# A change to a kernel

A Trainium2 kernel in raw Bass. Each change is traced through the code before it is run; then its result is given, and at the end why.

## The inputs

The reference program's inputs, by name, type and shape:

~~~text
dense_ctx: float32 [1024, 16]
ids: int32 [1024, 32]
tbl_0: float32 [1250, 64]
tbl_1: float32 [12500, 64]
tbl_2: float32 [12500, 64]
tbl_3: float32 [125000, 64]
tbl_4: float32 [125000, 64]
tbl_5: float32 [12500, 64]
tbl_6: float32 [125000, 64]
tbl_7: float32 [1250, 64]
tbl_8: float32 [1000, 64]
tbl_9: float32 [12500, 64]
tbl_10: float32 [1000, 64]
tbl_11: float32 [12500, 64]
tbl_12: float32 [1250, 64]
tbl_13: float32 [1000, 64]
tbl_14: float32 [12500, 64]
tbl_15: float32 [1250, 64]
tbl_16: float32 [1000, 64]
tbl_17: float32 [12500, 64]
tbl_18: float32 [1000, 64]
tbl_19: float32 [1250, 64]
tbl_20: float32 [1250, 64]
tbl_21: float32 [1000, 64]
tbl_22: float32 [1000, 64]
tbl_23: float32 [12500, 64]
tbl_24: float32 [1000, 64]
tbl_25: float32 [1250, 64]
tbl_26: float32 [1250, 64]
tbl_27: float32 [1250, 64]
tbl_28: float32 [1000, 64]
tbl_29: float32 [1000, 64]
tbl_30: float32 [1000, 64]
tbl_31: float32 [1000, 64]
W_top1: float32 [208, 512]
b_top1: float32 [512]
W_top2: float32 [512, 256]
b_top2: float32 [256]
W_top3: float32 [256, 1]
L0_rec_W1: float32 [128, 1024]
L0_rec_b1: float32 [128]
L0_rec_W2: float32 [128, 2048]
L0_rec_b2: float32 [128]
~~~

## The kernel

This version passes the check below.

~~~python
import concourse.bass as bass
from concourse import mybir
from contextlib import ExitStack
B = 1024
F = 32
D = 64
O = 128
H = 64
DENSE = 16
HID1, HID2 = 512, 256
M1, M2 = HID1 // 128, HID2 // 128
P = 128
CB = 8
N = CB * D
CHUNKS = B // CB
PAIRS = CHUNKS // 2
BT = B // P
GS = P // F
PAIR_GATHERS = 2 * CB // GS
ROW = B * D + 1024
SH = P // F
HALF = F // 2
REM = 2 * HALF
K1 = HALF // SH
K2 = F // SH - K1
A2 = H // F
T_NEAR = A2 * K1
T_SPLIT = T_NEAR + K2
U = 6
def build_dlrm(nc, a):
    fp32 = mybir.dt.float32
    fp32r = mybir.dt.float32r
    i32 = mybir.dt.int32
    ALU = mybir.AluOpType
    ACT = mybir.ActivationFunctionType
    ctx = ExitStack()
    with ctx:
        def sb(name, shape, dt=fp32):
            return ctx.enter_context(nc.sbuf_tensor(name, shape, dt))
        def ps(name, shape):
            return ctx.enter_context(nc.psum_tensor(name, shape, fp32))
        def sem(name):
            return ctx.enter_context(nc.semaphore(name))
        emb = nc.dram_tensor("emb_rows", [2 * F, ROW], fp32, kind="Internal")
        ids_n = sb("ids_n", [PAIRS, GS, PAIR_GATHERS, F], i32)
        ids_f = sb("ids_f", [PAIRS, PAIR_GATHERS, F * GS])
        table_row = sb("table_row", [P, 1])
        idx_all = sb("idx_all", [P, PAIR_GATHERS, PAIRS], i32)
        idx = [sb(f"idx_{s}", [P, PAIR_GATHERS], i32) for s in range(3)]
        gathered = [sb(f"gathered_{s}", [P, PAIR_GATHERS, D]) for s in range(3)]
        ident = sb("ident", [P, P])
        bias1 = sb("bias1", [P, 1])
        bias2 = sb("bias2", [P, 1])
        w1T = sb("w1T", [P, K1, O])
        w1remT = sb("w1remT", [3 * REM, 2, O], fp32r)
        w2T = sb("w2T", [P, K2, O])
        w2hi = sb("w2hi", [P, T_SPLIT, O], fp32r)
        w2lo = sb("w2lo", [P, T_SPLIT, O], fp32r)
        w16hi = sb("w16hi", [P, HALF], fp32r)
        h0 = [sb(f"h0_{s}", [P, N]) for s in range(2)]
        near = [sb(f"near_{s}", [P, K1, N]) for s in range(3)]
        far = [sb(f"far_{s}", [P, K2, N]) for s in range(2)]
        rem_a = sb("rem_a", [REM, N])
        rem_b = sb("rem_b", [REM, N])
        rem_prod = sb("rem_prod", [REM, N])
        rem_parts = sb("rem_parts", [3 * REM, N], fp32r)
        prod1 = sb("prod1", [P, K1, N])
        x1 = sb("x1", [H, N])
        x1rep = sb("x1rep", [P, A2, N])
        pnear = sb("pnear", [P, A2, K1, N])
        pfar = sb("pfar", [P, A2, K2, N])
        phi = sb("phi", [P, T_SPLIT, N], fp32r)
        plo = sb("plo", [P, T_SPLIT, N], fp32r)
        z1 = sb("z1", [P, B])
        z2 = sb("z2", [P, B])
        dense_n = sb("dense_n", [P, BT, DENSE])
        wt1a = sb("wt1a", [P, HID1])
        wt1b = sb("wt1b", [P, HID1])
        wt2 = sb("wt2", [P, HID1 // P, HID2])
        wt3 = sb("wt3", [P, HID2 // P])
        bt1 = sb("bt1", [P, HID1 // P])
        bt2 = sb("bt2", [P, HID2 // P])
        y = sb("y", [1, B])
        acc1 = [ps(f"acc1_{s}", [P, N]) for s in range(2)]
        acc2 = [ps(f"acc2_{s}", [P, N]) for s in range(2)]
        x1p = [ps(f"x1p_{s}", [P, A2 * N]) for s in range(2)]
        tp = [x1p[1][:, h * N:(h + 1) * N] for h in range(2)]
        top_acc = [acc1[0], acc1[1], x1p[0][:, 0:N], x1p[0][:, N:2 * N]]
        w1n = near[2][:, 0:2, :].rearrange("o a n -> o (a n)")
        w1rem = [near[2][:, 2, 3 * REM * u:3 * REM * (u + 1)] for u in range(2)]
        w2n = far[1][:, :, :].rearrange("o a n -> o (a n)")
        w1wide = prod1[:, :, :].rearrange("o a n -> o (a n)")
        w2wide = pnear[:, :, :, :].rearrange("o a k n -> o (a k n)")
        w2staged = pfar[:, 0, :, :]
        w1staged = pfar[:, 1, 0, :]
        hid1 = [near[2][:, :, :], near[0][:, :, :]]
        hid2 = [prod1[:, 2 * h:2 * h + 2, :] for h in range(2)]
        w1_in = sem("w1_in")
        w2_in = sem("w2_in")
        small_in = sem("small_in")
        top_in = sem("top_in")
        ids_in = sem("ids_in")
        ids_float = sem("ids_float")
        ids_turned = sem("ids_turned")
        idx_all_ready = sem("idx_all_ready")
        idx_ready = sem("idx_ready")
        lookups_begun = sem("lookups_begun")
        rows_gathered = [sem(f"rows_gathered_{s}") for s in range(3)]
        emb_stored = sem("emb_stored")
        top_zero = sem("top_zero")
        ident_zero = sem("ident_zero")
        ident_ready = sem("ident_ready")
        w1_step = sem("w1_step")
        w1_staged = sem("w1_staged")
        w1_second = sem("w1_second")
        w2_wide = sem("w2_wide")
        w2_second = sem("w2_second")
        far_staged = sem("far_staged")
        near_staged = sem("near_staged")
        part_hi = sem("part_hi")
        p1_first = sem("p1_first")
        tp_filled = sem("tp_filled")
        tp_copied = sem("tp_copied")
        near_in = [sem(f"near_in_{s}") for s in range(3)]
        far_in = [sem(f"far_in_{s}") for s in range(2)]
        x1rep_in = sem("x1rep_in")
        x1p_ready = sem("x1p_ready")
        rem_in = sem("rem_in")
        rem_prod_ready = sem("rem_prod_ready")
        rem_hi_ready = sem("rem_hi_ready")
        rem_lo_ready = sem("rem_lo_ready")
        stores_begun = sem("stores_begun")
        copies_begun = sem("copies_begun")
        p1_ready = sem("p1_ready")
        pnear_ready = sem("pnear_ready")
        pfar_ready = sem("pfar_ready")
        hi_near_ready = sem("hi_near_ready")
        hi_far_ready = sem("hi_far_ready")
        lo_near_ready = sem("lo_near_ready")
        lo_far_ready = sem("lo_far_ready")
        hi_near_used = sem("hi_near_used")
        far_used = sem("far_used")
        lo_used = sem("lo_used")
        acc1_ready = sem("acc1_ready")
        acc2_ready = sem("acc2_ready")
        x1_ready = sem("x1_ready")
        z1_ready = sem("z1_ready")
        z2_ready = sem("z2_ready")
        dense_placed = sem("dense_placed")
        top_mm = sem("top_mm")
        top_ready = sem("top_ready")
        y_mm = sem("y_mm")
        y_ready = sem("y_ready")
        y_stored = sem("y_stored")
        GATHERS = 16 * PAIR_GATHERS
        STORES = 16 * 2
        LOADS = 16 * (1 + K1)
        SMALL_DMAS = 3
        TOP_DMAS = 7
        def diagonals(wide, shift, row0=0):
            base = wide[:, 64 * row0 + shift:64 * row0 + shift + 1]
            return bass.AP(base.tensor, base.offset, [list(base.ap[0]), [SH, K1], [65, F], [1, SH]])
        def in_tiles(staged):
            return staged.rearrange("o (k i q) -> o k i q", k=K1, i=F)
        def columns(staged):
            return [staged[:, k * P:(k + 1) * P] for k in range(K1)]
        def flat(t):
            return t.rearrange("p k o -> p (k o)")
        W1_TURN = (columns(w1staged), P)
        REM_TURN = (w1rem, 3 * REM)
        FAR_TURNS = [(columns(w2staged[:, h, :]), P) for h in range(A2)]
        NEAR_TURNS = [(columns(w2staged[:, A2 + h, :]), P) for h in range(A2)]
        DENSE_TURNS = [([dense_n[:, 4 * h + t, :] for t in range(4)], DENSE) for h in range(2)]
        N_TURNS = 2 + len(FAR_TURNS) + len(NEAR_TURNS) + len(DENSE_TURNS)
        TOP_ORDER = [*range(0, M1), *range(2 * M1, 2 * M1 + M2), *range(M1, 2 * M1), *range(2 * M1 + M2, 2 * M1 + 2 * M2)]
        TOP_ACC = {n: top_acc[t % len(top_acc)] for t, n in enumerate(TOP_ORDER)}
        def software_pipeline(eng, step):
            for c in range(U):
                step(c, 0, c, c)
            turns = CHUNKS // U - 1
            with eng.Fori(1, turns) as turn:
                for u in range(U):
                    step(turn * U + u, turn, u, None)
            for c in range(turns * U, CHUNKS):
                step(c, c // U, c % U, c)
        def within(at, ahead):
            return at is None or at + ahead < CHUNKS
        def begun(at):
            return at is None or at > 0
        block = ctx.enter_context(nc.Block())
        @block.gpsimd
        def _(pool):
            nc.gpsimd.memset(ident[:, :], 0.0).then_inc(ident_zero, 1)
            pool.wait_ge(ident_zero, 1)
            nc.gpsimd.affine_select(out=ident[:, :], in_=ident[:, :], compare_op=ALU.not_equal, fill=1.0,
                                    base=0, pattern=[[-1, P]], channel_multiplier=1).then_inc(ident_ready, 1)
            nc.gpsimd.memset(wt1a[0:H, :], 0.0)
            nc.gpsimd.memset(z1[0:H, :], 0.0).then_inc(top_zero, 1)
            pool.wait_ge(idx_all_ready, 1)
            def place_idx(pair, s):
                nc.gpsimd.tensor_copy(idx[s][:, :].unsqueeze(2), idx_all[:, :, bass.ds(pair, 1)]).then_inc(idx_ready, 1)
                pool.wait_ge(idx_ready, pair + 1)
                pool.sem_inc(lookups_begun, 1)
            def gather(g, s):
                nc.gpsimd.indirect_dma_start(
                    out=gathered[s][:, g, :], out_offset=None, in_=a["tables"],
                    in_offset=bass.IndirectOffsetOnAxis(ap=idx[s][:, g:g + 1], axis=0)).then_inc(rows_gathered[s], 16)
            def remainder_products(pair):
                pool.wait_ge(rem_in, 32 * pair + 32)
                pool.wait_ge(rem_lo_ready, pair)
                nc.gpsimd.tensor_tensor(rem_prod[:, :], rem_a[:, :], rem_b[:, :], ALU.mult).then_inc(rem_prod_ready, 1)
            for pair in range(3):
                place_idx(pair, pair)
                for g in range(PAIR_GATHERS):
                    gather(g, pair)
            def step(c, turn, u, at):
                pair, odd = turn * (U // 2) + u // 2, u % 2
                if within(at, 2):
                    pool.wait_ge(acc1_ready, c + 2)
                    pool.wait_ge(near_in[(u + 2) % 3], LOADS * (turn * (U // 3)) + LOADS * ((u + 2) // 3 + 1))
                    nc.gpsimd.tensor_tensor(prod1[:, :, :], near[(u + 2) % 3][:, :, :],
                                            h0[odd][:, :].unsqueeze(1).to_broadcast([P, K1, N]), ALU.mult
                                            ).then_inc(p1_ready, 1)
                if odd and within(at, 3):
                    remainder_products(pair + 2)
                if not odd and within(at, 2):
                    pool.wait_ge(rem_hi_ready, pair + 2)
                    pool.wait_ge(p1_ready, c + 3)
                    nc.gpsimd.tensor_tensor(rem_parts[2 * REM:3 * REM, :], rem_prod[:, :],
                                            rem_parts[0:REM, :].bitcast(fp32), ALU.subtract).then_inc(rem_lo_ready, 1)
                    pool.wait_ge(rem_lo_ready, pair + 2)
                if within(at, 7 - odd):
                    if not odd:
                        pool.wait_ge(emb_stored, STORES * pair + STORES)
                        place_idx(pair + 3, u // 2)
                    for g in range(2 * odd, 2 * odd + 2):
                        gather(g, u // 2)
            remainder_products(1)
            software_pipeline(pool, step)
        @block.sync
        def _(sp):
            sp.dma_start(ids_n[:, :, :, :], a["ids"].rearrange("(r q g) f -> r q g f", q=GS, g=PAIR_GATHERS)
                         ).then_inc(ids_in, 16)
            sp.dma_start(table_row[:, :], a["table_rows"]).then_inc(ids_in, 16)
            sp.dma_start(w1n, a["L0_rec_W1"]).then_inc(w1_in, 16)
            sp.dma_start(w2n, a["L0_rec_W2"]).then_inc(w2_in, 16)
            sp.dma_start(bias1[:, :], a["L0_rec_b1"].rearrange("(p one) -> p one", one=1)).then_inc(small_in, 16)
            sp.dma_start(bias2[:, :], a["L0_rec_b2"].rearrange("(p one) -> p one", one=1)).then_inc(small_in, 16)
            sp.dma_start(dense_n[:, :, :], a["dense_ctx"].rearrange("(t p) c -> p t c", p=P)).then_inc(small_in, 16)
            def load_near(col, s2, s3):
                sp.dma_start(h0[s2][:, :], bass.AP(emb, col, [[ROW, F], [0, SH], [1, N]])).then_inc(near_in[s3], 16)
                for k in range(K1):
                    src = bass.AP(emb, SH * k * ROW + col, [[ROW, F], [ROW, SH], [1, N]])
                    sp.dma_start(near[s3][:, k, :], src).then_inc(near_in[s3], 16)
            def load_far(col, s):
                for k in range(K2):
                    src = bass.AP(emb, SH * (K1 + k) * ROW + col, [[ROW, F], [ROW, SH], [1, N]])
                    sp.dma_start(far[s][:, k, :], src).then_inc(far_in[s], 16)
            def load_rem(col):
                for t, f0 in ((rem_a, 0), (rem_b, HALF)):
                    src = bass.AP(emb, f0 * ROW + col, [[ROW, HALF], [N, 2], [1, N]])
                    sp.dma_start(t[:, :], src).then_inc(rem_in, 16)
            def replicate_x1():
                for h in range(A2):
                    src = x1[F * h:F * (h + 1), :].unsqueeze(1).to_broadcast([F, SH, N])
                    sp.dma_start(x1rep[:, h, :], src).then_inc(x1rep_in, 16)
            def store_rows(pair, s, fills):
                sp.wait_ge(rows_gathered[s], GATHERS * fills)
                sp.sem_inc(stores_begun, 1)
                for f0 in (0, F):
                    dst = bass.AP(emb, f0 * ROW + pair * (2 * N), [[ROW, F], [PAIR_GATHERS * D, GS], [1, PAIR_GATHERS * D]])
                    sp.dma_start(dst, gathered[s][:, :, :]).then_inc(emb_stored, 16)
            store_rows(0, 0, 1)
            sp.wait_ge(emb_stored, STORES)
            load_near(0, 0, 0)
            load_rem(0)
            load_near(N, 1, 1)
            store_rows(1, 1, 1)
            load_far(0, 0)
            sp.wait_ge(x1_ready, 1)
            replicate_x1()
            sp.wait_ge(emb_stored, 2 * STORES)
            sp.wait_ge(tp_copied, 2)
            sp.wait_ge(p1_ready, 1)
            load_near(2 * N, 0, 2)
            sp.wait_ge(rem_prod_ready, 1)
            load_rem(2 * N)
            sp.wait_ge(w2_wide, 1)
            sp.wait_ge(w2_second, 1)
            load_far(N, 1)
            def load_top():
                sp.wait_ge(top_zero, 1)
                sp.dma_start(wt1a[0:DENSE, :], a["W_top1"][2 * O - H:2 * O - H + DENSE, :]).then_inc(top_in, 16)
                sp.dma_start(wt1a[H:P, :], a["W_top1"][0:O - H, :]).then_inc(top_in, 16)
                sp.dma_start(wt1b[:, :], a["W_top1"][O - H:2 * O - H, :]).then_inc(top_in, 16)
                sp.dma_start(wt2[:, :, :], a["W_top2"].rearrange("(k p) n -> p k n", p=P)).then_inc(top_in, 16)
                with nc.allow_non_contiguous_dma(reason="short columns of biases"):
                    sp.dma_start(wt3[:, :], a["W_top3"].rearrange("(k p) one -> p (k one)", p=P)).then_inc(top_in, 16)
                    sp.dma_start(bt1[:, :], a["b_top1"].rearrange("(k p) -> p k", p=P)).then_inc(top_in, 16)
                    sp.dma_start(bt2[:, :], a["b_top2"].rearrange("(k p) -> p k", p=P)).then_inc(top_in, 16)
            def step(c, turn, u, at):
                pair, odd = turn * (U // 2) + u // 2, u % 2
                if within(at, 1):
                    sp.wait_ge(x1_ready, c + 2)
                    sp.sem_inc(copies_begun, 1)
                    sp.wait_ge(x1p_ready, c + 1)
                    replicate_x1()
                if odd and within(at, 3):
                    sp.wait_ge(emb_stored, STORES * pair + 3 * STORES)
                    sp.wait_ge(rem_prod_ready, pair + 2)
                    load_rem((c + 3) * N)
                if within(at, 3):
                    sp.wait_ge(pnear_ready, c + 1)
                    sp.wait_ge(p1_ready, c + 2)
                    load_near((c + 3) * N, 1 - odd, u % 3)
                if within(at, 2):
                    sp.wait_ge(pfar_ready, c + 1)
                    load_far((c + 2) * N, odd)
                if not odd and within(at, 5):
                    store_rows(pair + 2, (u // 2 + 2) % 3, turn + (u // 2 + 2) // 3 + 1)
                if at == 3:
                    load_top()
            software_pipeline(sp, step)
            sp.wait_ge(y_ready, 2)
            sp.dma_start(a["out"].rearrange("b one -> one b"), y[:, :]).then_inc(y_stored, 16)
            sp.wait_ge(y_stored, 16)
        @block.vector
        def _(dve):
            dve.wait_ge(ids_in, 32)
            nc.vector.tensor_copy(ids_f[:, :, :].rearrange("r g (f q) -> r g f q", q=GS),
                                  ids_n[:, :, :, :].rearrange("r q g f -> r g f q")).then_inc(ids_float, 1)
            dve.wait_ge(ids_turned, 1)
            nc.vector.tensor_scalar(idx_all[:, :, :], tp[0][:, 0:PAIR_GATHERS * PAIRS].rearrange(
                "p (g r) -> p g r", g=PAIR_GATHERS), table_row[:, :], None, ALU.add).then_inc(idx_all_ready, 1)
            dve.wait_ge(w1_in, 16)
            dve.wait_ge(idx_ready, 2)
            w1im = w1n.rearrange("o (i m) -> o i m", i=F)
            w1mi = w1n.rearrange("o (m i) -> o i m", i=F)
            wide1 = w1wide.rearrange("o (i m) -> o i m", m=2 * F)
            nc.vector.tensor_tensor(wide1[:, :, 0:F], w1im, w1mi, ALU.add)
            nc.vector.tensor_tensor(wide1[:, :, F:2 * F], w1im, w1mi, ALU.add)
            for u in range(2):
                last = nc.vector.memset(w1rem[u], 0.0)
            last.then_inc(w1_step, 1)
            dve.wait_ge(w1_step, 1)
            nc.vector.tensor_copy(w1wide[:, 0:65 * (F - 1) + 1:65], w1n[:, 0:(F + 1) * (F - 1) + 1:F + 1]).then_inc(w1_step, 1)
            w16 = w1wide[:, HALF:HALF + 65 * (HALF - 1) + 1:65]
            nc.vector.tensor_copy(w16hi[:, :], w16).then_inc(w1_step, 1)
            dve.wait_ge(w1_step, 3)
            nc.vector.tensor_copy(in_tiles(w1staged), diagonals(w1wide, 0)).then_inc(w1_staged, 1)
            for u in range(2):
                hi0, lo1, hi2 = (w1rem[u][:, b * REM + u:(b + 1) * REM:2] for b in range(3))
                nc.vector.tensor_copy(hi0, w16hi[:, :].bitcast(fp32))
                nc.vector.tensor_tensor(lo1, w16, w16hi[:, :].bitcast(fp32), ALU.subtract)
                last = nc.vector.tensor_copy(hi2, w16hi[:, :].bitcast(fp32))
            last.then_inc(w1_second, 1)
            dve.wait_ge(w2_in, 16)
            wide2 = w2wide.rearrange("o (h m) -> o h m", m=2 * F)
            nc.vector.tensor_copy(wide2[:, :, 0:F], w2n.rearrange("o (h m) -> o h m", m=F)).then_inc(w2_wide, 1)
            dve.wait_ge(w2_wide, 1)
            dve.wait_ge(w2_second, 1)
            for h in range(A2):
                last = nc.vector.tensor_copy(in_tiles(w2staged[:, h, :]), diagonals(w2wide, SH * K1, F * h))
            last.then_inc(far_staged, 1)
            dve.wait_ge(tp_filled, 1)
            nc.vector.tensor_copy(flat(w1T[:, :, :]), tp[0][:, 0:K1 * P]).then_inc(tp_copied, 1)
            dve.wait_ge(tp_filled, 2)
            nc.vector.tensor_copy(flat(w1remT[:, :, :]), tp[1][0:3 * REM, 0:2 * P]).then_inc(tp_copied, 1)
            dve.wait_ge(top_zero, 1)
            for h in range(2):
                dve.wait_ge(tp_filled, 3 + h)
                nc.vector.tensor_copy(z1[0:DENSE, h * N:(h + 1) * N], tp[h][0:DENSE, :]).then_inc(tp_copied, 1)
            def low_weights(h):
                hi, lo = (flat(w[:, K1 * h:K1 * (h + 1), :]) for w in (w2hi, w2lo))
                dve.wait_ge(part_hi, h + 1)
                nc.vector.tensor_tensor(lo, tp[1 - h % 2][:, :], hi.bitcast(fp32), ALU.subtract).then_inc(tp_copied, 1)
            def products1(s, ks):
                return nc.vector.tensor_tensor(prod1[:, ks, :], near[s][:, ks, :],
                                               h0[s][:, :].unsqueeze(1).to_broadcast([P, len(range(K1)[ks]), N]), ALU.mult)
            dve.wait_ge(near_in[0], LOADS)
            products1(0, slice(0, K1 // 2)).then_inc(p1_first, 1)
            products1(0, slice(K1 // 2, K1)).then_inc(p1_ready, 1)
            dve.wait_ge(rem_in, 32)
            nc.vector.tensor_tensor(rem_prod[:, :], rem_a[:, :], rem_b[:, :], ALU.mult).then_inc(rem_prod_ready, 1)
            dve.wait_ge(tp_filled, 5)
            nc.vector.tensor_copy(flat(w2T[:, :, :]), tp[0][:, :]).then_inc(tp_copied, 1)
            dve.wait_ge(rem_hi_ready, 1)
            nc.vector.tensor_tensor(rem_parts[2 * REM:3 * REM, :], rem_prod[:, :],
                                    rem_parts[0:REM, :].bitcast(fp32), ALU.subtract).then_inc(rem_lo_ready, 1)
            low_weights(0)
            dve.wait_ge(acc1_ready, 1)
            dve.wait_ge(near_in[1], LOADS)
            products1(1, slice(0, K1)).then_inc(p1_ready, 1)
            for h in range(1, T_SPLIT // K1):
                low_weights(h)
            def products2(out, h0part, s, k):
                return nc.vector.tensor_tensor(
                    out, h0part.unsqueeze(1).to_broadcast([P, A2, k, N]),
                    x1p[s][:, :].rearrange("p (a n) -> p a n", a=A2).unsqueeze(2).to_broadcast([P, A2, k, N]), ALU.mult)
            def low(parts, whole):
                return nc.vector.tensor_tensor(plo[:, parts, :], whole.rearrange("p a k n -> p (a k) n"),
                                               phi[:, parts, :].bitcast(fp32), ALU.subtract)
            def step(c, turn, u, at):
                odd = u % 2
                dve.wait_ge(x1p_ready, c + 1)
                dve.wait_ge(near_in[u % 3], LOADS * (turn * (U // 3)) + LOADS * (u // 3 + 1))
                if begun(at):
                    dve.wait_ge(lo_near_ready, c)
                products2(pnear[:, :, :, :], near[u % 3][:, :, :], odd, K1).then_inc(pnear_ready, 1)
                dve.wait_ge(far_in[odd], 16 * K2 * (turn * (U // 2)) + 16 * K2 * (u // 2 + 1))
                if begun(at):
                    dve.wait_ge(lo_far_ready, c)
                    dve.wait_ge(far_used, c)
                products2(pfar[:, :, :, :], far[odd][:, :, :], odd, K2).then_inc(pfar_ready, 1)
                dve.wait_ge(hi_near_ready, c + 1)
                if begun(at):
                    dve.wait_ge(lo_used, c)
                low(slice(0, T_NEAR), pnear[:, :, :, :]).then_inc(lo_near_ready, 1)
                dve.wait_ge(hi_far_ready, c + 1)
                low(slice(T_NEAR, T_SPLIT), pfar[:, 0:1, :, :]).then_inc(lo_far_ready, 1)
            software_pipeline(dve, step)
        @block.tensor
        def _(pe):
            pe.wait_ge(ident_ready, 1)
            pe.wait_ge(ids_float, 1)
            for g in range(PAIR_GATHERS):
                mm = nc.tensor.transpose(tp[0][:, g * PAIRS:(g + 1) * PAIRS], ids_f[:, g, :],
                                         ident[0:PAIRS, 0:PAIRS])
            mm.then_inc(ids_turned, 1)
            pe.wait_ge(idx_all_ready, 1)
            def turn(n, sources, rows):
                if n >= 2:
                    pe.wait_ge(tp_copied, n - 1)
                for k, src in enumerate(sources):
                    mm = nc.tensor.transpose(tp[n % 2][0:rows, k * P:(k + 1) * P], src, ident[:, :])
                mm.then_inc(tp_filled, 1)
            pe.wait_ge(w1_staged, 1)
            turn(0, *W1_TURN)
            pe.wait_ge(w1_second, 1)
            turn(1, *REM_TURN)
            def top1(n):
                h, m = n // M1, n % M1
                cols, mc, acc = slice(h * N, (h + 1) * N), slice(m * P, (m + 1) * P), TOP_ACC[n]
                nc.tensor.matmul(acc[:, :], wt1a[:, mc], z1[:, cols], start=True, stop=False)
                nc.tensor.matmul(acc[:, :], wt1b[:, mc], z2[:, cols], start=False, stop=True).then_inc(top_mm, 1)
            pe.wait_ge(small_in, 16 * SMALL_DMAS)
            for h in range(2):
                turn(2 + h, *DENSE_TURNS[h])
            pe.wait_ge(far_staged, 1)
            turn(4, *FAR_TURNS[1])
            pe.wait_ge(near_staged, 1)
            turn(5, *NEAR_TURNS[0])
            def keep_running(count):
                for _ in range(count):
                    nc.tensor.matmul(acc2[1][:, :], w1T[:, 0, :], flat(w1T[:, 0:N // O, :]), start=True, stop=True)
            def tiles1(s, ks):
                for k in ks:
                    nc.tensor.matmul(acc1[s][:, :], w1T[:, k, :], prod1[:, k, :], start=(k == 0), stop=False)
            def remainder1(s):
                nc.tensor.matmul(acc1[s][:, :], w1remT[:, s, :], rem_parts[:, :],
                                 start=False, stop=True).then_inc(acc1_ready, 1)
            def layer1(s):
                tiles1(s, range(K1))
                remainder1(s)
            def high(s, parts):
                for t in parts:
                    nc.tensor.matmul(acc2[s][:, :], w2lo[:, t, :], phi[:, t, :], start=(t == 0), stop=False)
                    mm = nc.tensor.matmul(acc2[s][:, :], w2hi[:, t, :], phi[:, t, :], start=False, stop=(t == T_SPLIT - 1))
                return mm
            def low(s, parts):
                for t in parts:
                    mm = nc.tensor.matmul(acc2[s][:, :], w2hi[:, t, :], plo[:, t, :], start=False, stop=False)
                return mm
            def whole(s):
                for k in range(K2):
                    mm = nc.tensor.matmul(acc2[s][:, :], w2T[:, k, :], pfar[:, 1, k, :], start=False, stop=False)
                return mm
            keep_running(2)
            pe.wait_ge(p1_first, 1)
            tiles1(0, range(0, K1 // 2))
            pe.wait_ge(p1_ready, 1)
            tiles1(0, range(K1 // 2, K1))
            pe.wait_ge(rem_lo_ready, 1)
            remainder1(0)
            turn(6, *NEAR_TURNS[1])
            turn(7, *FAR_TURNS[0])
            pe.wait_ge(p1_ready, 2)
            layer1(1)
            pe.wait_ge(x1p_ready, 1)
            keep_running(4)
            pe.wait_ge(pnear_ready, 1)
            keep_running(4)
            def step(c, turn, u, at):
                pair, odd = turn * (U // 2) + u // 2, u % 2
                pe.wait_ge(hi_near_ready, c + 1)
                if at is None or at >= 2:
                    pe.wait_ge(z2_ready, c - 1)
                high(odd, range(0, T_NEAR)).then_inc(hi_near_used, 1)
                if within(at, 2):
                    pe.wait_ge(p1_ready, c + 3)
                    pe.wait_ge(rem_lo_ready, pair + 2)
                    pe.wait_ge(z1_ready, c + 1)
                    layer1(odd)
                elif at == CHUNKS - 2:
                    pe.wait_ge(top_in, 16 * TOP_DMAS)
                    pe.wait_ge(tp_copied, N_TURNS)
                    pe.wait_ge(z1_ready, CHUNKS - 1)
                    top1(0)
                else:
                    pe.wait_ge(z1_ready, CHUNKS)
                    top1(1)
                    pe.wait_ge(pfar_ready, CHUNKS - 1)
                    top1(2)
                    top1(3)
                pe.wait_ge(pfar_ready, c + 1)
                whole(odd).then_inc(far_used, 1)
                pe.wait_ge(lo_near_ready, c + 1)
                low(odd, range(0, T_NEAR))
                pe.wait_ge(lo_far_ready, c + 1)
                low(odd, range(T_NEAR, T_SPLIT)).then_inc(lo_used, 1)
                pe.wait_ge(hi_far_ready, c + 1)
                high(odd, range(T_NEAR, T_SPLIT)).then_inc(acc2_ready, 1)
            software_pipeline(pe, step)
            def top_done(n):
                first = (n - 2 * M1) // M2 * M1 + M1 - 1 if n >= 2 * M1 else None
                free = TOP_ORDER.index(n) - len(top_acc) + 1
                return free if first is None else max(free, TOP_ORDER.index(first) + 1)
            def top2(h):
                for m in range(M2):
                    n = 2 * M1 + h * M2 + m
                    pe.wait_ge(top_ready, top_done(n))
                    for k in range(M1):
                        mm = nc.tensor.matmul(TOP_ACC[n][:, :], wt2[:, k, m * P:(m + 1) * P],
                                              hid1[h][:, k, :], start=(k == 0), stop=(k == M1 - 1))
                    mm.then_inc(top_mm, 1)
            def top3(h):
                pe.wait_ge(top_ready, TOP_ORDER.index(2 * M1 + h * M2 + M2 - 1) + 1)
                for k in range(M2):
                    mm = nc.tensor.matmul(acc2[h][0:1, :], wt3[:, k:k + 1], hid2[h][:, k, :],
                                          start=(k == 0), stop=(k == M2 - 1))
                mm.then_inc(y_mm, 1)
            top2(0)
            pe.wait_ge(z2_ready, CHUNKS)
            for n in range(M1, 2 * M1):
                pe.wait_ge(top_ready, top_done(n))
                top1(n)
            top3(0)
            top2(1)
            top3(1)
        @block.scalar
        def _(act):
            def relu_sums(acc, bias, rows, z, c, ready):
                for b in range(CB):
                    cols = slice(b * D, (b + 1) * D)
                    ins = nc.scalar.activation(acc[rows, cols], acc[rows, cols], ACT.Relu, bias=bias[rows, :],
                                               accum_out=z[rows, bass.ds(c * CB + b, 1)])
                ins.then_inc(ready, 1)
            def hidden1(s):
                nc.scalar.activation(x1[:, :], acc1[s][0:H, :], ACT.Relu, bias=bias1[0:H, :]).then_inc(x1_ready, 1)
            def direct1(c, s):
                relu_sums(acc1[s], bias1, slice(H, P), z1, c, z1_ready)
            def direct2(c, s):
                act.wait_ge(acc2_ready, c + 1)
                relu_sums(acc2[s], bias2, slice(0, P), z2, c, z2_ready)
            def remainder_hi(pair):
                act.wait_ge(rem_prod_ready, pair + 1)
                nc.scalar.copy(rem_parts[0:REM, :], rem_prod[:, :])
                nc.scalar.copy(rem_parts[REM:2 * REM, :], rem_prod[:, :]).then_inc(rem_hi_ready, 1)
            act.wait_ge(ident_ready, 1)
            nc.scalar.activation(y[0:1, 0:1], ident[0:1, 0:1], ACT.Relu)
            act.wait_ge(w2_in, 16)
            nc.scalar.copy(w2wide.rearrange("o (h m) -> o h m", m=2 * F)[:, :, F:2 * F],
                           w2n.rearrange("o (h m) -> o h m", m=F)).then_inc(w2_second, 1)
            act.wait_ge(w2_second, 1)
            act.wait_ge(w2_wide, 1)
            for h in range(A2):
                last = nc.scalar.copy(in_tiles(w2staged[:, A2 + h, :]), diagonals(w2wide, 0, F * h))
            last.then_inc(near_staged, 1)
            def high_weights(h):
                act.wait_ge(tp_filled, 6 + h)
                nc.scalar.copy(flat(w2hi[:, K1 * h:K1 * (h + 1), :]), tp[1 - h % 2][:, :]).then_inc(part_hi, 1)
            high_weights(0)
            remainder_hi(0)
            act.wait_ge(small_in, 16 * SMALL_DMAS)
            act.wait_ge(acc1_ready, 1)
            hidden1(0)
            for h in range(1, T_SPLIT // K1):
                high_weights(h)
            direct1(0, 0)
            def copy_x1rep(s):
                nc.scalar.copy(x1p[s][:, :], x1rep[:, :, :].rearrange("p a n -> p (a n)")).then_inc(x1p_ready, 1)
            act.wait_ge(x1rep_in, 16 * A2)
            copy_x1rep(0)
            def top_relu(n):
                second, h, m = n >= 2 * M1, *divmod(n % (2 * M1), M2 if n >= 2 * M1 else M1)
                act.wait_ge(top_mm, TOP_ORDER.index(n) + 1)
                nc.scalar.activation((hid2 if second else hid1)[h][:, m, :], TOP_ACC[n][:, :], ACT.Relu,
                                     bias=(bt2 if second else bt1)[:, m:m + 1]).then_inc(top_ready, 1)
            def step(c, turn, u, at):
                pair, odd = turn * (U // 2) + u // 2, u % 2
                if within(at, 1):
                    act.wait_ge(acc1_ready, c + 2)
                    act.wait_ge(x1rep_in, 16 * A2 * c + 16 * A2)
                    hidden1(1 - odd)
                if not odd and at != 0 and within(at, 2):
                    remainder_hi(pair + 1)
                act.wait_ge(pnear_ready, c + 1)
                if begun(at):
                    act.wait_ge(hi_near_used, c)
                nc.scalar.copy(phi[:, 0:T_NEAR, :], pnear[:, :, :, :].rearrange("p a k n -> p (a k) n")).then_inc(hi_near_ready, 1)
                if within(at, 1):
                    act.wait_ge(x1rep_in, 16 * A2 * c + 32 * A2)
                    if begun(at):
                        act.wait_ge(pfar_ready, c)
                    else:
                        act.wait_ge(tp_copied, N_TURNS)
                    copy_x1rep(1 - odd)
                act.wait_ge(pfar_ready, c + 1)
                if begun(at):
                    act.wait_ge(acc2_ready, c)
                nc.scalar.copy(phi[:, T_NEAR:T_SPLIT, :], pfar[:, 0, :, :]).then_inc(hi_far_ready, 1)
                if at == 0:
                    remainder_hi(1)
                if at == CHUNKS - 1:
                    for n in TOP_ORDER[0:M1]:
                        top_relu(n)
                if begun(at):
                    direct2(c - 1, 1 - odd)
                if within(at, 1):
                    direct1(c + 1, 1 - odd)
            software_pipeline(act, step)
            direct2(CHUNKS - 1, 1)
            for n in TOP_ORDER[M1:]:
                top_relu(n)
            for h in range(2):
                act.wait_ge(y_mm, h + 1)
                nc.scalar.copy(y[0:1, h * N:(h + 1) * N], acc2[h][0:1, :]).then_inc(y_ready, 1)
def kernel(**inputs):
    import numpy as _np
    import concourse.bacc as _bacc
    from concourse import mybir as _mybir
    from concourse.bass_utils import run_bass_kernel_spmd as _run
    nc = _bacc.Bacc("TRN2", target_bir_lowering=False, num_devices=1)
    tables = [_np.asarray(inputs.pop(f"tbl_{f}")) for f in range(F)]
    first_row = _np.cumsum([0] + [t.shape[0] for t in tables[:-1]])
    inputs["tables"] = _np.concatenate(tables, axis=0)
    inputs["table_rows"] = _np.repeat(first_row.astype(_np.float32), GS)[:, None]
    arrays, aps = {}, {}
    for name, value in inputs.items():
        v = _np.ascontiguousarray(value)
        arrays[f"in_{name}"] = v
        aps[name] = nc.dram_tensor(f"in_{name}", v.shape, _mybir.dt.from_np(v.dtype), kind="ExternalInput").ap()
    aps["out"] = nc.dram_tensor("out_y", (B, 1), _mybir.dt.float32, kind="ExternalOutput").ap()
    build_dlrm(nc, aps)
    r = _run(nc, [arrays], core_ids=[0])
    return r.results[0]["out_y"]
~~~

## The check

Each version is built for the chip and then run in the instruction-level simulator with its race detector on. The run must end, and the outputs must be finite and agree with the reference within bounds. A version can fail by a data race, a semaphore race, a deadlock, NaN or inf, wrong values, a read of memory that it has not written, or a refusal by the build. The simulator fills memory that was never written with NaN and refuses most reads of bytes that still belong to an earlier tile.

## Change 1, to the kernel above

~~~diff
--- before.py
+++ after.py
@@ -25,7 +25,10 @@
 K2 = F // SH - K1
 A2 = H // F
 T_NEAR = A2 * K1
-T_SPLIT = T_NEAR + K2
+T_DMA = 2
+T_FAR = T_NEAR + K2
+T_SPLIT = T_FAR + 1
+T_WHOLE = T_NEAR + A2 * K2 - T_SPLIT
 U = 6
 def build_dlrm(nc, a):
     fp32 = mybir.dt.float32
@@ -53,7 +56,7 @@
         bias2 = sb("bias2", [P, 1])
         w1T = sb("w1T", [P, K1, O])
         w1remT = sb("w1remT", [3 * REM, 2, O], fp32r)
-        w2T = sb("w2T", [P, K2, O])
+        w2T = sb("w2T", [P, T_WHOLE, O])
         w2hi = sb("w2hi", [P, T_SPLIT, O], fp32r)
         w2lo = sb("w2lo", [P, T_SPLIT, O], fp32r)
         w16hi = sb("w16hi", [P, HALF], fp32r)
@@ -65,12 +68,13 @@
         rem_prod = sb("rem_prod", [REM, N])
         rem_parts = sb("rem_parts", [3 * REM, N], fp32r)
         prod1 = sb("prod1", [P, K1, N])
-        x1 = sb("x1", [H, N])
+        x1 = sb("x1", [P, N])
         x1rep = sb("x1rep", [P, A2, N])
         pnear = sb("pnear", [P, A2, K1, N])
         pfar = sb("pfar", [P, A2, K2, N])
         phi = sb("phi", [P, T_SPLIT, N], fp32r)
         plo = sb("plo", [P, T_SPLIT, N], fp32r)
+        sums1 = sb("sums1", [P, B])
         z1 = sb("z1", [P, B])
         z2 = sb("z2", [P, B])
         dense_n = sb("dense_n", [P, BT, DENSE])
@@ -134,6 +138,12 @@
         p1_ready = sem("p1_ready")
         pnear_ready = sem("pnear_ready")
         pfar_ready = sem("pfar_ready")
+        hi_dma_ready = sem("hi_dma_ready")
+        minus_ready = sem("minus_ready")
+        lo_begun = sem("lo_begun")
+        lo_dma_in = sem("lo_dma_in")
+        lo_dma_used = sem("lo_dma_used")
+        sums1_copied = sem("sums1_copied")
         hi_near_ready = sem("hi_near_ready")
         hi_far_ready = sem("hi_far_ready")
         lo_near_ready = sem("lo_near_ready")
@@ -143,7 +153,6 @@
         lo_used = sem("lo_used")
         acc1_ready = sem("acc1_ready")
         acc2_ready = sem("acc2_ready")
-        x1_ready = sem("x1_ready")
         z1_ready = sem("z1_ready")
         z2_ready = sem("z2_ready")
         dense_placed = sem("dense_placed")
@@ -174,6 +183,7 @@
         N_TURNS = 2 + len(FAR_TURNS) + len(NEAR_TURNS) + len(DENSE_TURNS)
         TOP_ORDER = [*range(0, M1), *range(2 * M1, 2 * M1 + M2), *range(M1, 2 * M1), *range(2 * M1 + M2, 2 * M1 + 2 * M2)]
         TOP_ACC = {n: top_acc[t % len(top_acc)] for t, n in enumerate(TOP_ORDER)}
+        PARTS = [range(T_FAR, T_SPLIT), range(0, K1), range(K1, T_NEAR), range(T_NEAR, T_FAR)]
         def software_pipeline(eng, step):
             for c in range(U):
                 step(c, 0, c, c)
@@ -209,6 +219,11 @@
                 pool.wait_ge(rem_in, 32 * pair + 32)
                 pool.wait_ge(rem_lo_ready, pair)
                 nc.gpsimd.tensor_tensor(rem_prod[:, :], rem_a[:, :], rem_b[:, :], ALU.mult).then_inc(rem_prod_ready, 1)
+            def low_parts(c):
+                pool.wait_ge(minus_ready, c + 1)
+                pool.sem_inc(lo_begun, 1)
+                nc.gpsimd.dma_start(plo[:, 0:T_DMA, :], pnear[:, 0, 0:T_DMA, :], accum_op=ALU.add
+                                    ).then_inc(lo_dma_in, 16)
             for pair in range(3):
                 place_idx(pair, pair)
                 for g in range(PAIR_GATHERS):
@@ -221,6 +236,7 @@
                     nc.gpsimd.tensor_tensor(prod1[:, :, :], near[(u + 2) % 3][:, :, :],
                                             h0[odd][:, :].unsqueeze(1).to_broadcast([P, K1, N]), ALU.mult
                                             ).then_inc(p1_ready, 1)
+                low_parts(c)
                 if odd and within(at, 3):
                     remainder_products(pair + 2)
                 if not odd and within(at, 2):
@@ -277,7 +293,7 @@
             load_near(N, 1, 1)
             store_rows(1, 1, 1)
             load_far(0, 0)
-            sp.wait_ge(x1_ready, 1)
+            sp.wait_ge(z1_ready, 1)
             replicate_x1()
             sp.wait_ge(emb_stored, 2 * STORES)
             sp.wait_ge(tp_copied, 2)
@@ -301,23 +317,24 @@
             def step(c, turn, u, at):
                 pair, odd = turn * (U // 2) + u // 2, u % 2
                 if within(at, 1):
-                    sp.wait_ge(x1_ready, c + 2)
+                    sp.wait_ge(z1_ready, c + 2)
                     sp.sem_inc(copies_begun, 1)
                     sp.wait_ge(x1p_ready, c + 1)
                     replicate_x1()
-                if odd and within(at, 3):
-                    sp.wait_ge(emb_stored, STORES * pair + 3 * STORES)
-                    sp.wait_ge(rem_prod_ready, pair + 2)
-                    load_rem((c + 3) * N)
                 if within(at, 3):
                     sp.wait_ge(pnear_ready, c + 1)
                     sp.wait_ge(p1_ready, c + 2)
                     load_near((c + 3) * N, 1 - odd, u % 3)
+                if not odd and within(at, 5):
+                    store_rows(pair + 2, (u // 2 + 2) % 3, turn + (u // 2 + 2) // 3 + 1)
                 if within(at, 2):
                     sp.wait_ge(pfar_ready, c + 1)
                     load_far((c + 2) * N, odd)
                 if not odd and within(at, 5):
-                    store_rows(pair + 2, (u // 2 + 2) % 3, turn + (u // 2 + 2) // 3 + 1)
+                    sp.wait_ge(emb_stored, STORES * pair + 3 * STORES)
+                    sp.sem_inc(stores_begun, 1)
+                    sp.wait_ge(rem_prod_ready, pair + 2)
+                    load_rem((c + 4) * N)
                 if at == 3:
                     load_top()
             software_pipeline(sp, step)
@@ -370,10 +387,11 @@
             for h in range(2):
                 dve.wait_ge(tp_filled, 3 + h)
                 nc.vector.tensor_copy(z1[0:DENSE, h * N:(h + 1) * N], tp[h][0:DENSE, :]).then_inc(tp_copied, 1)
-            def low_weights(h):
-                hi, lo = (flat(w[:, K1 * h:K1 * (h + 1), :]) for w in (w2hi, w2lo))
-                dve.wait_ge(part_hi, h + 1)
-                nc.vector.tensor_tensor(lo, tp[1 - h % 2][:, :], hi.bitcast(fp32), ALU.subtract).then_inc(tp_copied, 1)
+            def low_weights(n):
+                tiles = PARTS[n]
+                hi, lo = (flat(w[:, tiles.start:tiles.stop, :]) for w in (w2hi, w2lo))
+                dve.wait_ge(part_hi, n + 1)
+                nc.vector.tensor_tensor(lo, tp[n % 2][:, 0:len(tiles) * O], hi.bitcast(fp32), ALU.subtract).then_inc(tp_copied, 1)
             def products1(s, ks):
                 return nc.vector.tensor_tensor(prod1[:, ks, :], near[s][:, ks, :],
                                                h0[s][:, :].unsqueeze(1).to_broadcast([P, len(range(K1)[ks]), N]), ALU.mult)
@@ -383,29 +401,30 @@
             dve.wait_ge(rem_in, 32)
             nc.vector.tensor_tensor(rem_prod[:, :], rem_a[:, :], rem_b[:, :], ALU.mult).then_inc(rem_prod_ready, 1)
             dve.wait_ge(tp_filled, 5)
-            nc.vector.tensor_copy(flat(w2T[:, :, :]), tp[0][:, :]).then_inc(tp_copied, 1)
+            nc.vector.tensor_copy(flat(w2T[:, :, :]), tp[0][:, len(PARTS[0]) * O:K2 * O])
+            low_weights(0)
             dve.wait_ge(rem_hi_ready, 1)
             nc.vector.tensor_tensor(rem_parts[2 * REM:3 * REM, :], rem_prod[:, :],
                                     rem_parts[0:REM, :].bitcast(fp32), ALU.subtract).then_inc(rem_lo_ready, 1)
-            low_weights(0)
+            low_weights(1)
             dve.wait_ge(acc1_ready, 1)
             dve.wait_ge(near_in[1], LOADS)
             products1(1, slice(0, K1)).then_inc(p1_ready, 1)
-            for h in range(1, T_SPLIT // K1):
-                low_weights(h)
+            for n in range(2, len(PARTS)):
+                low_weights(n)
             def products2(out, h0part, s, k):
                 return nc.vector.tensor_tensor(
                     out, h0part.unsqueeze(1).to_broadcast([P, A2, k, N]),
                     x1p[s][:, :].rearrange("p (a n) -> p a n", a=A2).unsqueeze(2).to_broadcast([P, A2, k, N]), ALU.mult)
             def low(parts, whole):
-                return nc.vector.tensor_tensor(plo[:, parts, :], whole.rearrange("p a k n -> p (a k) n"),
-                                               phi[:, parts, :].bitcast(fp32), ALU.subtract)
+                return nc.vector.tensor_tensor(plo[:, parts, :], whole, phi[:, parts, :].bitcast(fp32), ALU.subtract)
             def step(c, turn, u, at):
                 odd = u % 2
                 dve.wait_ge(x1p_ready, c + 1)
                 dve.wait_ge(near_in[u % 3], LOADS * (turn * (U // 3)) + LOADS * (u // 3 + 1))
                 if begun(at):
                     dve.wait_ge(lo_near_ready, c)
+                    dve.wait_ge(lo_dma_in, 16 * c)
                 products2(pnear[:, :, :, :], near[u % 3][:, :, :], odd, K1).then_inc(pnear_ready, 1)
                 dve.wait_ge(far_in[odd], 16 * K2 * (turn * (U // 2)) + 16 * K2 * (u // 2 + 1))
                 if begun(at):
@@ -415,9 +434,14 @@
                 dve.wait_ge(hi_near_ready, c + 1)
                 if begun(at):
                     dve.wait_ge(lo_used, c)
-                low(slice(0, T_NEAR), pnear[:, :, :, :]).then_inc(lo_near_ready, 1)
+                low(slice(T_DMA, T_NEAR), pnear[:, :, :, :].rearrange("p a k n -> p (a k) n")[:, T_DMA:T_NEAR, :]).then_inc(lo_near_ready, 1)
                 dve.wait_ge(hi_far_ready, c + 1)
-                low(slice(T_NEAR, T_SPLIT), pfar[:, 0:1, :, :]).then_inc(lo_far_ready, 1)
+                low(slice(T_NEAR, T_SPLIT), pfar[:, :, :, :].rearrange("p a k n -> p (a k) n")[:, 0:T_SPLIT - T_NEAR, :]
+                    ).then_inc(lo_far_ready, 1)
+                if at in (CHUNKS - 2, CHUNKS - 1):
+                    half = slice(0, B // 2) if at == CHUNKS - 2 else slice(B // 2, B)
+                    dve.wait_ge(z1_ready, at + 1)
+                    nc.vector.tensor_copy(z1[H:P, half], sums1[H:P, half]).then_inc(sums1_copied, 1)
             software_pipeline(dve, step)
         @block.tensor
         def _(pe):
@@ -464,7 +488,7 @@
                 remainder1(s)
             def high(s, parts):
                 for t in parts:
-                    nc.tensor.matmul(acc2[s][:, :], w2lo[:, t, :], phi[:, t, :], start=(t == 0), stop=False)
+                    nc.tensor.matmul(acc2[s][:, :], w2lo[:, t, :], phi[:, t, :], start=(t == T_DMA), stop=False)
                     mm = nc.tensor.matmul(acc2[s][:, :], w2hi[:, t, :], phi[:, t, :], start=False, stop=(t == T_SPLIT - 1))
                 return mm
             def low(s, parts):
@@ -472,8 +496,8 @@
                     mm = nc.tensor.matmul(acc2[s][:, :], w2hi[:, t, :], plo[:, t, :], start=False, stop=False)
                 return mm
             def whole(s):
-                for k in range(K2):
-                    mm = nc.tensor.matmul(acc2[s][:, :], w2T[:, k, :], pfar[:, 1, k, :], start=False, stop=False)
+                for k in range(T_WHOLE):
+                    mm = nc.tensor.matmul(acc2[s][:, :], w2T[:, k, :], pfar[:, 1, K2 - T_WHOLE + k, :], start=False, stop=False)
                 return mm
             keep_running(2)
             pe.wait_ge(p1_first, 1)
@@ -495,7 +519,9 @@
                 pe.wait_ge(hi_near_ready, c + 1)
                 if at is None or at >= 2:
                     pe.wait_ge(z2_ready, c - 1)
-                high(odd, range(0, T_NEAR)).then_inc(hi_near_used, 1)
+                high(odd, range(T_DMA, T_NEAR))
+                pe.wait_ge(hi_dma_ready, c + 1)
+                high(odd, range(0, T_DMA)).then_inc(hi_near_used, 1)
                 if within(at, 2):
                     pe.wait_ge(p1_ready, c + 3)
                     pe.wait_ge(rem_lo_ready, pair + 2)
@@ -505,17 +531,20 @@
                     pe.wait_ge(top_in, 16 * TOP_DMAS)
                     pe.wait_ge(tp_copied, N_TURNS)
                     pe.wait_ge(z1_ready, CHUNKS - 1)
-                    top1(0)
                 else:
                     pe.wait_ge(z1_ready, CHUNKS)
+                    pe.wait_ge(sums1_copied, 1)
+                    top1(0)
                     top1(1)
                     pe.wait_ge(pfar_ready, CHUNKS - 1)
                     top1(2)
                     top1(3)
                 pe.wait_ge(pfar_ready, c + 1)
                 whole(odd).then_inc(far_used, 1)
+                pe.wait_ge(lo_dma_in, 16 * c + 16)
+                low(odd, range(0, T_DMA)).then_inc(lo_dma_used, 1)
                 pe.wait_ge(lo_near_ready, c + 1)
-                low(odd, range(0, T_NEAR))
+                low(odd, range(T_DMA, T_NEAR))
                 pe.wait_ge(lo_far_ready, c + 1)
                 low(odd, range(T_NEAR, T_SPLIT)).then_inc(lo_used, 1)
                 pe.wait_ge(hi_far_ready, c + 1)
@@ -541,6 +570,7 @@
                 mm.then_inc(y_mm, 1)
             top2(0)
             pe.wait_ge(z2_ready, CHUNKS)
+            pe.wait_ge(sums1_copied, 2)
             for n in range(M1, 2 * M1):
                 pe.wait_ge(top_ready, top_done(n))
                 top1(n)
@@ -549,19 +579,17 @@
             top3(1)
         @block.scalar
         def _(act):
-            def relu_sums(acc, bias, rows, z, c, ready):
+            def relu_sums(out, acc, bias, z, c, ready):
                 for b in range(CB):
                     cols = slice(b * D, (b + 1) * D)
-                    ins = nc.scalar.activation(acc[rows, cols], acc[rows, cols], ACT.Relu, bias=bias[rows, :],
-                                               accum_out=z[rows, bass.ds(c * CB + b, 1)])
+                    ins = nc.scalar.activation(out[:, cols], acc[:, cols], ACT.Relu, bias=bias[:, :],
+                                               accum_out=z[:, bass.ds(c * CB + b, 1)])
                 ins.then_inc(ready, 1)
-            def hidden1(s):
-                nc.scalar.activation(x1[:, :], acc1[s][0:H, :], ACT.Relu, bias=bias1[0:H, :]).then_inc(x1_ready, 1)
-            def direct1(c, s):
-                relu_sums(acc1[s], bias1, slice(H, P), z1, c, z1_ready)
-            def direct2(c, s):
+            def layer1(c, s):
+                relu_sums(x1, acc1[s], bias1, sums1, c, z1_ready)
+            def layer2(c, s):
                 act.wait_ge(acc2_ready, c + 1)
-                relu_sums(acc2[s], bias2, slice(0, P), z2, c, z2_ready)
+                relu_sums(acc2[s], acc2[s], bias2, z2, c, z2_ready)
             def remainder_hi(pair):
                 act.wait_ge(rem_prod_ready, pair + 1)
                 nc.scalar.copy(rem_parts[0:REM, :], rem_prod[:, :])
@@ -576,17 +604,18 @@
             for h in range(A2):
                 last = nc.scalar.copy(in_tiles(w2staged[:, A2 + h, :]), diagonals(w2wide, 0, F * h))
             last.then_inc(near_staged, 1)
-            def high_weights(h):
-                act.wait_ge(tp_filled, 6 + h)
-                nc.scalar.copy(flat(w2hi[:, K1 * h:K1 * (h + 1), :]), tp[1 - h % 2][:, :]).then_inc(part_hi, 1)
+            def high_weights(n):
+                tiles = PARTS[n]
+                act.wait_ge(tp_filled, 5 + n)
+                nc.scalar.copy(flat(w2hi[:, tiles.start:tiles.stop, :]), tp[n % 2][:, 0:len(tiles) * O]).then_inc(part_hi, 1)
             high_weights(0)
+            high_weights(1)
             remainder_hi(0)
             act.wait_ge(small_in, 16 * SMALL_DMAS)
             act.wait_ge(acc1_ready, 1)
-            hidden1(0)
-            for h in range(1, T_SPLIT // K1):
-                high_weights(h)
-            direct1(0, 0)
+            layer1(0, 0)
+            for n in range(2, len(PARTS)):
+                high_weights(n)
             def copy_x1rep(s):
                 nc.scalar.copy(x1p[s][:, :], x1rep[:, :, :].rearrange("p a n -> p (a n)")).then_inc(x1p_ready, 1)
             act.wait_ge(x1rep_in, 16 * A2)
@@ -601,13 +630,18 @@
                 if within(at, 1):
                     act.wait_ge(acc1_ready, c + 2)
                     act.wait_ge(x1rep_in, 16 * A2 * c + 16 * A2)
-                    hidden1(1 - odd)
+                    layer1(c + 1, 1 - odd)
                 if not odd and at != 0 and within(at, 2):
                     remainder_hi(pair + 1)
                 act.wait_ge(pnear_ready, c + 1)
                 if begun(at):
                     act.wait_ge(hi_near_used, c)
-                nc.scalar.copy(phi[:, 0:T_NEAR, :], pnear[:, :, :, :].rearrange("p a k n -> p (a k) n")).then_inc(hi_near_ready, 1)
+                products = pnear[:, :, :, :].rearrange("p a k n -> p (a k) n")
+                if begun(at):
+                    act.wait_ge(lo_dma_used, c)
+                nc.scalar.activation(plo[:, 0:T_DMA, :], products[:, 0:T_DMA, :], ACT.Copy, scale=-1.0).then_inc(minus_ready, 1)
+                nc.scalar.copy(phi[:, T_DMA:T_NEAR, :], products[:, T_DMA:T_NEAR, :]).then_inc(hi_near_ready, 1)
+                nc.scalar.copy(phi[:, 0:T_DMA, :], products[:, 0:T_DMA, :]).then_inc(hi_dma_ready, 1)
                 if within(at, 1):
                     act.wait_ge(x1rep_in, 16 * A2 * c + 32 * A2)
                     if begun(at):
@@ -618,18 +652,16 @@
                 act.wait_ge(pfar_ready, c + 1)
                 if begun(at):
                     act.wait_ge(acc2_ready, c)
-                nc.scalar.copy(phi[:, T_NEAR:T_SPLIT, :], pfar[:, 0, :, :]).then_inc(hi_far_ready, 1)
+                nc.scalar.copy(phi[:, T_NEAR:T_SPLIT, :], pfar[:, :, :, :].rearrange("p a k n -> p (a k) n")[:, 0:T_SPLIT - T_NEAR, :]).then_inc(hi_far_ready, 1)
                 if at == 0:
                     remainder_hi(1)
                 if at == CHUNKS - 1:
                     for n in TOP_ORDER[0:M1]:
                         top_relu(n)
                 if begun(at):
-                    direct2(c - 1, 1 - odd)
-                if within(at, 1):
-                    direct1(c + 1, 1 - odd)
+                    layer2(c - 1, 1 - odd)
             software_pipeline(act, step)
-            direct2(CHUNKS - 1, 1)
+            layer2(CHUNKS - 1, 1)
             for n in TOP_ORDER[M1:]:
                 top_relu(n)
             for h in range(2):
~~~

### Trace

1. The hunks in order.
- Constants: K1=4, K2=4, A2=2, T_NEAR=8, so T_DMA=2, T_FAR=12, T_SPLIT=13, T_WHOLE=3.
- Buffers: `w2T` 4→3 tiles; `w2hi`, `w2lo`, `phi`, `plo` 12→13; `x1` [64,N]→[128,N]; new `sums1` [P,B].
- Semaphores: six added, `x1_ready` removed. `PARTS` added.
- Pool: `low_parts(c)`, an accumulating DMA `pnear`→`plo` tiles 0..1.
- SP: waits on `z1_ready`; `store_rows` before `load_far`; `load_rem` moved to even steps.
- DVE: `low_weights` by `PARTS`, `w2T` copy of tiles 1..3, `lo_dma_in` wait, `low` over 2..7 and 8..12, `sums1` copied into `z1`.
- PE: `high` starts at tile 2, `low(0..1)` after the DMA, `top1(0)` moved to the last step.
- ACT: `layer1` does hidden and sums together; minus copy and split phi copies.

2. Space. In bytes per partition: ids 4096, idx_all 1024, idx 48, gathered 3072, ident 512, w1T 2048, w1remT 1024, w2T 1536, w2hi+w2lo 13312, w16hi 64, h0 4096, near 24576, far 16384, the four rem buffers 8192, prod1 8192, x1 2048, x1rep 4096, pnear and pfar 32768, phi and plo 53248, sums1/z1/z2 12288, dense 512, wt1a/b 4096, wt2 4096, y 4096, small columns about 50. The sum is about 205,470 against about 208 KiB. It fits. PSUM stays at 8 banks.

3. Weight turns. Turn 4 is `FAR_TURNS[1]` in `tp[0]`: its tile 0 is product tile 12, its tiles 1..3 go to `w2T`. `PARTS[0]=range(12,13)`, `high_weights(0)` waits `tp_filled` 5 and reads `tp[0]`. Turn 5 → `tp[1]`, tiles 0..3, wait 6. Turn 6 → `tp[0]`, tiles 4..7, wait 7. Turn 7 → `tp[1]`, tiles 8..11, wait 8. `whole` reads `pfar[:, 1, K2 - T_WHOLE + k, :]`, that is 1..3, matching `w2T`. Copies count 1, 2, 3, 4, then `low_weights` 5..8 = `N_TURNS`. The copy to `w2T` has no increment, but `low_weights(0)` follows it on the FIFO Vector queue, so turn 6 (waits 5) is behind it.

4. Do two engines touch `tp[0]` together here? ACT `high_weights(0)` reads it after `tp_filled` 5, and the DVE `w2T` copy also waits only for `tp_filled` 5. No semaphore orders these two reads. The Trainium skill (PSUM page) says ACT and DVE reads on one bank and quadrant collide too. Both only read, so no byte depends on their order. In time, DVE first needs `near_in[0]` and two products plus the remainder product, after ACT could have read; that is likely but not enforced. This stays open as a risk, since a checker of bank conflicts might count it.

5. Prologue cycle? ACT: high 0, high 1 (`tp_filled` 6), `remainder_hi(0)`, `layer1(0,0)`, high 2, high 3. PE fills turn 5 after `tp_copied` 4, before it needs anything from those. DVE: `low_weights(0)` needs part_hi 1, rem low needs `rem_hi_ready` 1, `low_weights(1)` part_hi 2. PE `remainder1(0)` follows, turn 6 needs 5 copies, turn 7 six. `low_weights(2)` needs part_hi 3, given after `layer1(0,0)`. All move.

6. `plo[0:2]`. ACT writes −pnear rounded to fp32r (`ACT.Copy, scale=-1.0`), then the DMA adds full `pnear`, leaving product minus its high part. Is the DMA legal? The skill's DMA page puts both accumulate and a cast to float32r on GpSimd; it does not say whether they may be combined. The destination is SBUF and names each element once.
Order: ACT waits `lo_dma_used` c, writes, increments `minus_ready`; Pool waits c+1 and issues; PE waits `lo_dma_in` 16c+16, reads, increments `lo_dma_used`. With c=0: 1, 16, 1. c=60: waits 60, then 61, 976. c=127: 128, 2048. DMA c+1 cannot start before `lo_dma_used` c+1, so only one is in flight on the semaphore and partial counts cannot mix.

7. `pnear` reuse. DVE waits `lo_near_ready` c and `lo_dma_in` 16c. The copy of tiles 0..1 into `phi` comes after `hi_near_ready`; what covers its read? DVE at step c+1 also waits `x1p_ready` c+2, incremented by `copy_x1rep` issued after that copy on ACT's FIFO queue. That closes it.

8. `phi` and accumulation. ACT waits `hi_near_used` c, incremented after `high(0..1)`, PE's last near read. The first matmul of the group is t=2 with `start=(t == T_DMA)`; tiles 0, 1 and 8..12 start False; stop is at t=12. The bits are cleared once per group. Far tiles 8..12 are guarded by `acc2_ready` c, and `pfar` by `far_used`, `lo_far_ready`.

9. `x1` and `z1_ready`. Eight activations write `x1` and `sums1`, the last one increments. SP waits c+2 in step c, with `layer1(c + 1)` giving c+2 after the prologue's 1. Overwrite of `x1`: ACT first waits `x1rep_in` 32c+32, all c+1 replications. PE's `z1_ready` c+1 before rewriting `acc1[odd]` still covers all its reads.

10. SP reorder. Before: odd c, `(c+3)*N` = pair+2, last c=123. Now: even c, `(c+4)*N`, also pair+2, last c=122; same loads. `emb_stored` STORES*(pair+3) follows `store_rows(pair+2)`. `rem_prod_ready` pair+2 comes from Pool step c−1 (odd). `load_near` at odd c reads pair+2, whose store was awaited in step c−1; at c=0 it reads pair 1, awaited in the prologue. Can `store_rows` block it? Its second gathers come in Pool step c−1, behind `low_parts(c-1)`, which needs only `near_in`, x1 copies and PE work of earlier steps. No cycle.

11. Pool, PE, ACT together at step c. Pool products (p1_ready c+3), `low_parts` needs ACT's minus, which needs PE's `lo_dma_used` c from step c−1. On even steps Pool then forms rem low; PE `layer1` waits for it, with `rem_hi_ready` from ACT before the minus copy. At c=0 `remainder_hi(1)` comes later, after `pfar_ready` 1 and `x1rep_in` 64, neither needing PE step 0's second half. It moves.

12. The tail. DVE at 126 waits `z1_ready` 127 and copies columns 0..511 of rows 64..127; chunk 127 writes 1016..1023. PE at 127 waits `sums1_copied` 1 before `top1(0..3)`. ACT's first `top_relu` comes after `hi_dma_ready` 128, so PE reaches them. At 127 DVE copies the rest, and `sums1_copied` 2 guards `top1(4..7)`. Rows 0..63 of `z1` keep zeros and dense data. `acc1[0]` is free at `z1_ready` 127, `x1p[0]` at `pfar_ready` 127.

13. Weighing. Every data hazard followed has a wait; the tile counts and final steps agree. The riskiest new access is the accumulating DMA into `plo[:, 0:T_DMA]`, closed by `act.wait_ge(lo_dma_used, c)` and `pe.wait_ge(lo_dma_in, 16 * c + 16)`. The remaining doubt is the unordered pair of reads of `tp[0]` in step 4, which would be a bank conflict if reads alone are counted. The forecast is a pass, with that reservation.

Verdict before the run: it passes the check (chance of passing: 66 in 100).

### Result

The version failed with a data race.

~~~text
PsumBankConflict: PSUM bank conflict (core 0): DVE READ(x1p_1) and the earlier Activation READ(x1p_1) both use PSUM bank 6, partitions 0-31, and nothing orders them: the earlier instruction is Activation instruction #5 and engine DVE is only synchronized with Activation instructions through #2.
Prior Instruction I-2921 : ACT TensorCopy wait:S[tp_filled]>=5 out=[dt.float32r@w2hi_set+1536:[[1664, 128], [1, 128]]] in=[dt.float32@x1p_1_set:[[1024, 128], [1, 128]]]  update:S[part_hi]++1
Current Instruction I-1235 : DVE TensorCopy wait:S[tp_filled]>=5 out=[dt.float32@w2T_set:[[384, 128], [1, 384]]] in=[dt.float32@x1p_1_set+128:[[1024, 128], [1, 384]]] 
~~~

## Trying a fix

Step 4 found this: instruction #5, `high_weights(0)`, and the `w2T` copy both read `x1p_1` in bank 6 after only `tp_filled` 5, with DVE synchronized only through #2. The copy needs `part_hi` 1 first; the wait inside `low_weights(0)` comes too late.

~~~diff
--- before.py
+++ after.py
@@ -402,4 +402,5 @@
             nc.vector.tensor_tensor(rem_prod[:, :], rem_a[:, :], rem_b[:, :], ALU.mult).then_inc(rem_prod_ready, 1)
             dve.wait_ge(tp_filled, 5)
+            dve.wait_ge(part_hi, 1)
             nc.vector.tensor_copy(flat(w2T[:, :, :]), tp[0][:, len(PARTS[0]) * O:K2 * O])
             low_weights(0)
~~~

`part_hi` 1 is given when the ACT read completes, so the DVE read follows it. ACT reaches `high_weights(0)` without the DVE products, so no cycle appears, and no count or space changes. The other weight turns have one first reader, then `low_weights` behind `part_hi`. The remaining risk is a fault that this early one hid, above all in the accumulating DMA from fp32 into fp32r `plo`. Chance of passing: 77 in 100.

The patched version passed the check.

The run confirms that the ordered read cures the fault and that no second failure stood behind it; the patched version was not run on a chip. The wait adds only the missing order and gives up the overlap of the two reads of turn 4, but no part of the change. The accumulating DMA stays. The printed code shows no other place to mend: in turns 5, 6 and 7 DVE already reads behind `part_hi`.

## Why change 1 failed

The deciding rule is in the message and in the Trainium skill's PSUM page: reads against reads collide per bank and quadrant, even at disjoint columns, and colliding readers mostly get wrong data. Before the change DVE alone read turn 4, and ACT's first `high_weights(0)` took turn 5 in `tp[1]`, which DVE read only after `part_hi`. A chip would be harmed if the two reads overlapped; the earlier DVE work may keep them apart in time but does not force it (not run).

The trace in hindsight. Step 4 found the exact pair and kept it open as a risk, but played it down with "Both only read, so no byte depends on their order". That contradicts the page the same step cites, which counts such reads as a collision that returns wrong data. The step also leaned on likely timing, which orders nothing. The two printed waits for `tp_filled` 5, with `part_hi` awaited only in `low_weights(0)`, were enough to settle it.

Step 13 then said "Every data hazard followed has a wait", although step 4 had left one pair without, and gave the riskiest place to the accumulating DMA.

Step 6 left the legality of accumulate with a cast to float32r open. The patched version keeps that DMA and passes the build and simulator; that settles nothing about the chip. The space total of step 2 and the semaphore counts of steps 3, 6, 10 and 12 hold on a recount.

To carry over. When a change lets a second engine read a PSUM bank in the same 32-partition quadrant, check that semaphores order the two reads, even if they take disjoint columns. A shared wait on the producer orders neither read against the other.
